# A change to a kernel

A Trainium2 kernel in Tile for eight cores. Each change is traced through the code before it is run; then its result is given, and at the end why.

## The inputs

From the reference program:

~~~python
kernel_name = 'mk_decoder_postln_d1_seqx_r4_93de76'
~~~

The reference program's inputs, by name, type and shape, before any split over the cores:

~~~text
x: bfloat16 [8, 256, 512]
ctx_2048: bfloat16 [8, 256, 512]
L0_attn_Wq: bfloat16 [512, 512]
L0_attn_Wk: bfloat16 [512, 512]
L0_attn_Wv: bfloat16 [512, 512]
L0_attn_Wo: bfloat16 [512, 512]
L0_attn_Wdown: bfloat16 [32, 32]
L0_attn_Wup: bfloat16 [32, 32]
L0_xattn_decay: bfloat16 [1, 16, 1]
L0_ffn_gate_cp: bfloat16 [8134]
L0_ffn_up_cp: bfloat16 [8134]
L0_ffn_down_cp: bfloat16 [8134]
~~~

## The kernel

This version passes the check below.

~~~python
import numpy as np
import ml_dtypes
import concourse.bass as bass
from concourse import mybir
BF = mybir.dt.bfloat16
F32 = mybir.dt.float32
AF = mybir.ActivationFunctionType
OP = mybir.AluOpType
AX = mybir.AxisListType
GROUPS = [list(range(8))]
NC_PTS = 8134
N_W = 1 << 20
STEP = (NC_PTS - 1) / (N_W - 1)
EPS = 1e-5
SC = 2.0 ** -30
RCLAMP = 1e24 * SC
VMAX = float(np.finfo(np.float32).max) / 512 * SC * SC
PAD = 16 + 3 * NC_PTS + 16
def input_shard_spec():
    return {
        "x": (("core_a", "core_b", "hbm"), None, None),
        "ctx_2048": (("core_a", "core_b", "hbm"), None, None),
        "L0_attn_Wq": (("core_a", "core_b"), "hbm"),
        "L0_attn_Wk": (("core_a", "core_b"), "hbm"),
        "L0_attn_Wv": (("core_a", "core_b"), "hbm"),
        "L0_attn_Wo": (("core_a", "core_b"), "hbm"),
    }
def _catmull(f):
    return np.stack([
        0.5 * (-f + 2 * f * f - f ** 3),
        0.5 * (2 - 5 * f * f + 3 * f ** 3),
        0.5 * (f + 4 * f * f - 3 * f ** 3),
        0.5 * (-f * f + f ** 3),
    ])
def _base(r):
    return 1016 * r + (5 * r) // 8 - 2
def _spline_tables():
    p = np.arange(128.0)
    s = (p - 63.5) / 64
    basis = np.stack([s ** 0, s, 2 * s ** 2 - 1, 4 * s ** 3 - 3 * s])
    pinv = np.linalg.pinv(basis.T)
    q = np.arange(8192)
    t0 = 128 * q * STEP
    i0 = np.minimum(np.floor(t0).astype(int), NC_PTS - 2)
    d = t0 - i0
    u = d[None, :] + STEP * p[:, None]
    c0 = np.einsum("kp,jpq->jkq", pinv, _catmull(u))
    c1 = np.einsum("kp,jpq->jkq", pinv, _catmull(u - 1))
    seg0 = np.zeros((5, 4, 8192))
    seg1 = np.zeros((5, 4, 8192))
    seg0[:4] = c0
    seg1[1:] = c1
    high = u >= 1
    first = (d + STEP * 64 < 1) | (i0 >= NC_PTS - 2)
    high[:, i0 >= NC_PTS - 2] = False
    a = np.where(first, seg0, seg1)
    b = np.where(first, seg1 - seg0, seg0 - seg1)
    mask = np.where(first[None], high, ~high)
    table = np.zeros((8, 2, 2, 4, 8, 512), np.float32)
    for r in range(8):
        for half in range(2):
            qq = 1024 * r + 512 * half + np.arange(512)
            t = np.arange(512)
            start = _base(r) + 127 * (4 * half + t // 128) + t % 128
            for o in range(5):
                c = i0[qq] - 1 + o
                live = (np.abs(a[o][:, qq]).sum(0) + np.abs(b[o][:, qq]).sum(0)) > 0
                c = np.clip(c, 0, NC_PTS - 1)
                j = c - start
                assert np.all((j[live] >= 0) & (j[live] < 8)), (r, half, o)
                for kind, co in ((0, a), (1, b)):
                    for k in range(4):
                        tt = t[live]
                        np.add.at(table[r, half, kind, k], (j[live], tt), co[o, k, qq][live])
    table = table.reshape(8, 128, 512)
    lhs = np.zeros((2, 2, 4, 8, 128), np.float32)
    lhs[:] = basis[None, None, :, None, :]
    lhs = lhs.reshape(128, 128).astype(ml_dtypes.bfloat16)
    mask = mask.astype(np.float32).reshape(128, 8, 1024).transpose(1, 0, 2)
    return table.astype(ml_dtypes.bfloat16), lhs, np.ascontiguousarray(mask).astype(np.uint8)
def kernel(tc, ins, outs):
    nc = tc.nc
    PE, DVE, ACT, POOL, SP = nc.tensor, nc.vector, nc.scalar, nc.gpsimd, nc.sync
    x_d = ins["x"]
    ctx_d = ins["ctx_2048"]
    out = outs[0]
    table, basis, mask = _spline_tables()
    bf = ml_dtypes.bfloat16
    tab_d = nc.inline_tensor(table, name="spl_table")
    mask_d = nc.inline_tensor(mask, name="spl_mask")
    cst = np.zeros((128, 580), np.float32)
    cst[:, :128] = np.eye(128)
    cst[:, 128:132] = np.kron(np.eye(4), np.ones((32, 1)))
    kind = np.arange(128)[:, None] // 32 % 2
    cst[:, 324:452] = basis.astype(np.float32) * (kind == 0)
    cst[:, 452:580] = basis.astype(np.float32) * (kind == 1)
    cst[:8, 132:196] = np.tile(np.eye(8), (1, 8))
    cst[:4, 196:324] = np.kron(np.eye(4), np.ones((1, 32)))
    cst_d = nc.inline_tensor(cst.astype(bf), name="consts")
    pad_d = nc.dram_tensor("cp_pad", [PAD], BF)
    scale = float(1.0 / np.sqrt(32.0))
    from contextlib import ExitStack
    with ExitStack() as top:
        sb = top.enter_context(tc.tile_pool(name="sb", bufs=1))
        psS = top.enter_context(tc.tile_pool(name="psS", bufs=3, space=bass.MemoryType.PSUM))
        psA = top.enter_context(tc.tile_pool(name="psA", bufs=2, space=bass.MemoryType.PSUM))
        def bank(shape, dt=F32):
            return psA.tile(shape, dt, name="a", tag="a")
        def two_banks(shape):
            return psS.tile(shape, F32, name="s", tag="s")
        def evac(eng, o, i):
            if eng is ACT:
                ACT.copy(out=o, in_=i)
            else:
                eng.tensor_copy(out=o, in_=i)
        allQK = sb.tile([128, 8, 2, 2, 128], BF, name="allQK")
        allVO = sb.tile([128, 8, 2, 2, 128], BF, name="allVO")
        allGU = [sb.tile([128, 8, 2, 4, 128], BF, name=f"allGU{h}") for h in range(2)]
        allD = sb.tile([128, 8, 1024], BF, name="allD")
        every = [sb.tile([128, 8, 512], BF, name=f"every{t}") for t in range(2)]
        cc = top.enter_context(tc.collective(
            replica_groups=GROUPS, sems=7,
            shared_outs=[allQK[:], allVO[:], allGU[0][:], allGU[1][:], allD[:], every[0][:], every[1][:]]))
        top.enter_context(tc.manual_schedule())
        wqk = sb.tile([128, 2, 256], BF, name="wqk")
        wvo = sb.tile([128, 2, 256], BF, name="wvo")
        c_sb = sb.tile([128, 580], BF, name="c_sb")
        wds = sb.tile([128, 32], BF, name="wds")
        wus = sb.tile([128, 32], BF, name="wus")
        x_sb = sb.tile([128, 2, 512], BF, name="x_sb")
        ctx_sb = sb.tile([128, 2, 512], BF, name="ctx_sb")
        spl_l = (c_sb[:, 324:452], c_sb[:, 452:580])
        dec = sb.tile([4, 4], BF, name="dec")
        cps = [ins[n] for n in ("L0_ffn_gate_cp", "L0_ffn_up_cp", "L0_ffn_down_cp")]
        ident = c_sb[:, 0:128]
        def stacked(w):
            return bass.AP(w.tensor, w.offset, [[0, 4], [32, 32], [1, 32]])
        wd_d, wu_d = ins["L0_attn_Wdown"], ins["L0_attn_Wup"]
        edges = bass.AP(pad_d[:].tensor, 0, [[PAD - 16, 2], [1, 16]])
        POOL.dma_start(out=edges, in_=bass.AP(cps[0][:].tensor, 0, [[0, 2], [1, 16]]))
        tab = sb.tile([128, 512], BF, name="tab")
        msk = sb.tile([128, 1024], mybir.dt.uint8, name="msk")
        cpw = sb.tile([8, 3, 1024], BF, name="cpw")
        def windows(eng, p, m):
            src0 = pad_d[bass.ds(p * 1016 + (p * 5) // 8 + (14 + m * NC_PTS), 1)]
            eng.dma_start(out=cpw[:, m, :].rearrange("j (b s) -> j b s", b=8),
                          in_=bass.AP(src0.tensor, src0.offset, [[1, 8], [127, 8], [1, 128]]))
        def pad_copy(eng, m):
            eng.dma_start(out=pad_d[16 + m * NC_PTS:16 + (m + 1) * NC_PTS], in_=cps[m][:])
        pad_copy(SP, 0)
        ACT.dma_start(out=wds[:], in_=stacked(wd_d[:, :]))
        SP.dma_start(out=wqk[:, 0], in_=ins["L0_attn_Wq"][:, :])
        pad_copy(ACT, 1)
        SP.dma_start(out=wqk[:, 1], in_=ins["L0_attn_Wk"][:, :])
        pad_copy(ACT, 2)
        ACT.dma_start(out=c_sb[:], in_=cst_d[:])
        ACT.dma_start(out=x_sb[:], in_=x_d[0].rearrange("(t p) d -> p t d", p=128))
        pid_sp = SP.partition_id()
        windows(SP, pid_sp, 0)
        windows(SP, pid_sp, 1)
        SP.dma_start(out=wvo[:, 0], in_=ins["L0_attn_Wv"][:, :])
        SP.dma_start(out=wvo[:, 1], in_=ins["L0_attn_Wo"][:, :])
        SP.dma_start(out=ctx_sb[:], in_=ctx_d[0].rearrange("(t p) d -> p t d", p=128))
        with nc.allow_non_contiguous_dma(reason="16 elements"):
            SP.dma_start(out=dec[:], in_=ins["L0_xattn_decay"].rearrange("a (c h) b -> h (a c b)", h=4))
        windows(SP, pid_sp, 2)
        pid = POOL.partition_id()
        POOL.dma_start(out=tab[:], in_=tab_d[bass.ds(pid, 1), :, :].rearrange("a p t -> (a p) t"))
        POOL.dma_start(out=msk[:], in_=mask_d[bass.ds(pid, 1), :, :].rearrange("a p t -> (a p) t"))
        mhalf = sb.tile([128, 1], F32, name="mhalf")
        junk = sb.tile([128, 2], F32, name="junk")
        DVE.memset(mhalf[:], -0.5)
        ACT.activation(out=junk[:, 0:1], in_=mhalf[:], func=AF.Exp)
        ones = sb.tile([128, 128], BF, name="ones")
        DVE.memset(ones[:], 1.0)
        zeros = sb.tile([128, 512], BF, name="zeros")
        DVE.memset(zeros[:], 0.0)
        bdq = sb.tile([128, 128], BF, name="bdq")
        bdu = sb.tile([128, 128], BF, name="bdu")
        DVE.memset(bdq[:], 0.0)
        DVE.memset(bdu[:], 0.0)
        def warm(n, psum, cols=512):
            for _ in range(n):
                PE.matmul(psum, lhsT=ones[:], rhs=zeros[:, 0:cols], start=True, stop=True)
        negm = sb.tile([128, 2, 4, 128], BF, name="negm")
        DVE.memset(negm[:], 0.0)
        v_aug = sb.tile([128, 2, 16, 33], BF, name="v_aug")
        DVE.memset(v_aug[:, :, :, 32:33], 1.0)
        def block_diag(o, src):
            for b in range(4):
                DVE.tensor_copy(out=o[32 * b:32 * b + 32, 32 * b:32 * b + 32], in_=src[32 * b:32 * b + 32, :])
        def fold(w, rhs, dst, eng):
            pw = bank([128, 2, 2, 128])
            for c in range(2):
                for i in range(2):
                    PE.matmul(pw[:, c, i], lhsT=w[:, i, 128 * c:128 * c + 128], rhs=rhs[i], start=True, stop=True)
            evac(eng, dst[:], pw[:])
        warm_tile = two_banks([128, 2, 512])
        warm(4, warm_tile[:, 0])
        block_diag(bdq, wds)
        mineQK = sb.tile([128, 2, 2, 128], BF, name="mineQK")
        fold(wqk, (bdq[:], bdq[:]), mineQK, DVE)
        cc.remote_dma_broadcast_einops(allQK[:], mineQK[:], remote_sem=cc.sems[0], repeat="R p c i o -> S p R c i o")
        cc.wait_inc(cc.sems[0], 16, acquire=[allQK[:]])
        POOL.dma_start(out=wus[:], in_=stacked(wu_d[:, :]))
        mineVO = sb.tile([128, 2, 2, 128], BF, name="mineVO")
        bdv = sb.tile([128, 128], BF, name="bdv")
        bdqT = sb.tile([128, 128], BF, name="bdqT")
        def up_1():
            pt = bank([128, 128], BF)
            PE.transpose(pt[:], bdq[:], ident)
            ACT.copy(out=bdqT[:], in_=pt[:])
        def up_2():
            block_diag(bdu, wus)
            pt = bank([128, 128])
            PE.matmul(pt[:], lhsT=bdqT[:], rhs=bdu[:], start=True, stop=True)
            ACT.copy(out=bdv[:], in_=pt[:])
        def send_vo():
            fold(wvo, (bdv[:], ident), mineVO, ACT)
            cc.remote_dma_broadcast_einops(allVO[:], mineVO[:], remote_sem=cc.sems[1], repeat="R p c i o -> S p R c i o")
            cc.wait_inc(cc.sems[1], 16, acquire=[allVO[:]])
        def across(W, c, i):
            return W[:].rearrange("p (oc h) c i o -> p oc h c i o", h=2)[:, :, c // 2, c % 2, i]
        mineGU = sb.tile([128, 2, 2, 4, 128], BF, name="mineGU")
        mineD = sb.tile([128, 16, 64], BF, name="mineD")
        rep = c_sb[0:8, 132:196]
        prods = {}
        def spline_in(m):
            prods[m] = sb.tile([128, 512], BF, name="prod", bufs=3)
            pr = bank([128, 512])
            for h in range(2):
                PE.matmul(pr[64 * h:64 * h + 64], lhsT=rep, rhs=cpw[:, m, 512 * h:512 * h + 512], start=True, stop=True,
                          tile_position=(0, 64 * h), skip_group_check=True)
            DVE.tensor_tensor(out=prods[m][:], in0=pr[:], in1=tab[:], op=OP.mult)
        ABs = {}
        def spline_1(m, half):
            AB = ABs[m, half] = two_banks([128, 2, 512])
            for kind in range(2):
                lo = 64 * half
                PE.matmul(AB[:, kind], lhsT=spl_l[kind][lo:lo + 64, :], rhs=prods[m][lo:lo + 64, :], start=True, stop=(kind == 1))
        def spline_2(m, half):
            AB = ABs[m, half]
            tmp = sb.tile([128, 512], BF, name="spl_tmp", bufs=3)
            DVE.tensor_tensor(out=tmp[:], in0=AB[:, 1], in1=msk[:, 512 * half:512 * half + 512], op=OP.mult)
            PE.matmul(AB[:, 0], lhsT=ident, rhs=tmp[:], start=False, stop=True)
            ACT.copy(out=mineGU[:, half, m], in_=AB[:, 0].rearrange("p (i c) -> p c i", c=4))
        def down_1(k):
            half, lo = k // 2, 256 * (k % 2)
            AB = ABs[2, k] = bank([128, 2, 256])
            for kind in (1, 0):
                row = 64 * half
                PE.matmul(AB[:, kind], lhsT=spl_l[kind][row:row + 64, :], rhs=prods[2][row:row + 64, lo:lo + 256],
                          start=True, stop=(kind == 1))
        def down_2(k):
            AB = ABs[2, k]
            tmp = sb.tile([128, 256], BF, name="spl_tmp", bufs=3)
            DVE.tensor_tensor(out=tmp[:], in0=AB[:, 1], in1=msk[:, 256 * k:256 * k + 256], op=OP.mult)
            PE.matmul(AB[:, 0], lhsT=ident, rhs=tmp[:], start=False, stop=True)
            ACT.copy(out=mineD[:, :, 16 * k:16 * k + 16], in_=AB[:, 0].rearrange("p (i c) -> p c i", c=16))
        def send_gu(half):
            cc.remote_dma_broadcast_einops(allGU[half][:], mineGU[:, half], remote_sem=cc.sems[2 + half],
                                           repeat="R p m c i -> S p R m c i")
            cc.wait_inc(cc.sems[2 + half], 16, acquire=[allGU[half][:]])
        def send_d():
            cc.remote_dma_broadcast_einops(allD[:].rearrange("p r (c h) -> p r c h", c=16), mineD[:], remote_sem=cc.sems[4],
                                           repeat="R p c h -> S p R c h")
            cc.wait_inc(cc.sems[4], 16, acquire=[allD[:]])
        def transposed(src):
            pt = bank([128, 4, 256], BF)
            for t in range(2):
                for c in range(4):
                    PE.transpose(pt[:, c, 128 * t:128 * t + 128], src[:, t, 128 * c:128 * c + 128], ident)
            return pt
        xT = sb.tile([128, 4, 256], BF, name="xT")
        kv = sb.tile([128, 4, 256], F32, name="kv")
        rT = sb.tile([128, 4, 256], BF, name="rT")
        rC = sb.tile([128, 4, 256], BF, name="rC")
        r1 = sb.tile([128, 2, 512], F32, name="r1")
        decf = sb.tile([128, 4], F32, name="decf")
        def scan_in():
            pt = transposed(ctx_sb)
            ACT.activation(out=kv[:], in_=pt[:], func=AF.Square, scale=float(np.sqrt(SC)))
            pdec = bank([128, 4])
            PE.matmul(pdec[:], lhsT=c_sb[0:4, 196:324], rhs=dec[:], start=True, stop=True)
            DVE.tensor_copy(out=decf[:], in_=pdec[:])
        def scan(c):
            DVE.tensor_tensor_scan(out=rT[:, c], data0=decf[:, c:c + 1].to_broadcast([128, 256]), data1=kv[:, c], initial=0.0,
                                   op0=OP.mult, op1=OP.add)
        def clamp():
            DVE.tensor_scalar(out=rC[:], in0=rT[:], scalar1=-RCLAMP, scalar2=RCLAMP, op0=OP.max, op1=OP.min)
        def scan_out(t):
            pr = bank([128, 512], BF)
            for c in range(4):
                PE.transpose(pr[:, 128 * c:128 * c + 128], rC[:, c, 128 * t:128 * t + 128], ident)
            ACT.activation(out=r1[:, t], in_=pr[:], func=AF.Copy, bias=SC)
        qk = sb.tile([128, 4, 2, 256], BF, name="qk")
        nmT = sb.tile([128, 2, 4, 128], BF, name="nmT")
        yN = sb.tile([128, 2, 512], BF, name="yN")
        yT = sb.tile([128, 4, 256], BF, name="yT")
        def proj(g, eng):
            pp = bank([128, 2, 256])
            for i in range(2):
                for c in range(4):
                    PE.matmul(pp[:, i], lhsT=allQK[:, 2 * g + c // 2, c % 2, i], rhs=xT[:, c, :],
                              start=(c == 0), stop=(c == 3))
            evac(eng, qk[:, g], pp[:])
        def vproj(t, eng):
            pv = bank([128, 512])
            for c in range(4):
                PE.matmul(pv[:].rearrange("p (r o) -> p r o", r=4), lhsT=xT[:, c, 128 * t:128 * t + 128],
                          rhs=across(allVO, c, 0), start=(c == 0), stop=(c == 3))
            evac(eng, v_aug[:, t, :, 0:32], pv[:].rearrange("p (h e) -> p h e", h=16))
        def scores_max(t, gp, hp):
            s = two_banks([128, 2, 2, 256])
            for j in range(2):
                for hl in range(2):
                    lo, g = 64 * hp + 32 * hl, 2 * gp + j
                    PE.matmul(s[:, hl, j], lhsT=qk[lo:lo + 32, g, 0, 128 * t:128 * t + 128], rhs=qk[lo:lo + 32, g, 1, :],
                              start=True, stop=True)
            nm = negm[:, t, 2 * gp:2 * gp + 2].rearrange("p j (h r) -> p h j r", h=4)[:, 2 * hp:2 * hp + 2, :, 0]
            DVE.tensor_reduce(out=nm, in_=s[:], axis=AX.X, op=OP.max, negate=True)
        def max_T(t, gp):
            pn = bank([128, 2, 128], BF)
            for j in range(2):
                PE.transpose(pn[:, j], negm[:, t, 2 * gp + j], ident)
            DVE.tensor_copy(out=nmT[:, t, 2 * gp:2 * gp + 2], in_=pn[:])
        Ps = {}
        ys = {}
        def probs(t, gp, hp):
            st = two_banks([128, 2, 2, 256])
            warm(2 if hp == 0 else 0, st[:, 0].rearrange("p j n -> p (j n)"))
            for j in range(2):
                for kt in range(2):
                    for hl in range(2):
                        lo, g = 64 * hp + 32 * hl, 2 * gp + j
                        PE.matmul(st[:, hl, j, 128 * kt:128 * kt + 128], lhsT=qk[lo:lo + 32, g, 1, 128 * kt:128 * kt + 128],
                                  rhs=qk[lo:lo + 32, g, 0, 128 * t:128 * t + 128], start=True, stop=False)
                    for hl in range(2):
                        lo, g = 64 * hp + 32 * hl, 2 * gp + j
                        PE.matmul(st[:, hl, j, 128 * kt:128 * kt + 128], lhsT=ones[lo:lo + 32, :], rhs=nmT[lo:lo + 32, t, g, :],
                                  start=False, stop=True)
            P = sb.tile([128, 2, 2, 256], BF, name="P", bufs=6)
            ACT.activation(out=P[:], in_=st[:], func=AF.Exp, scale=scale)
            Ps[t, gp, hp] = P
        def values(t, gp):
            y = ys[t, gp] = bank([128, 8, 33])
            warm(2, y[:].rearrange("p h e -> p (h e)"), 264)
            for hp in range(2):
                for j in range(2):
                    for hl in range(2):
                        hh = 4 * j + 2 * hp + hl
                        for kt in range(2):
                            PE.matmul(y[:, hh], lhsT=Ps[t, gp, hp][:, hl, j, 128 * kt:128 * kt + 128], rhs=v_aug[:, kt, 8 * gp + hh, :],
                                      start=(kt == 0), stop=(kt == 1))
        def normalise(t, gp):
            y = ys[t, gp]
            rc = sb.tile([128, 8, 1], F32, name="rc", bufs=2)
            DVE.reciprocal(out=rc[:], in_=y[:, :, 32:33])
            DVE.tensor_tensor(out=yN[:, t, 256 * gp:256 * gp + 256].rearrange("p (h e) -> p h e", h=8), in0=y[:, :, 0:32],
                              in1=rc[:].to_broadcast([128, 8, 32]), op=OP.mult)
        def values_T(t, gp):
            py = bank([128, 2, 128], BF)
            for j in range(2):
                PE.transpose(py[:, j], yN[:, t, 256 * gp + 128 * j:256 * gp + 128 * j + 128], ident)
            ACT.copy(out=yT[:, 2 * gp:2 * gp + 2, 128 * t:128 * t + 128], in_=py[:])
        x2 = sb.tile([128, 2, 512], BF, name="x2")
        x2T = sb.tile([128, 2, 4, 128], BF, name="x2T")
        def ln_stats(src, name):
            st6 = sb.tile([128, 6], F32, name=name + "s6", bufs=2)
            mv = sb.tile([128, 2], F32, name=name + "mv", bufs=2)
            DVE.bn_stats(out=st6[:], in_=src)
            DVE.bn_aggr(out=mv[:], in_=st6[:])
            return mv
        def rsqrt(src, name):
            rs = sb.tile([128, 1], F32, name=name, bufs=2)
            POOL.tensor_tensor(out=rs[:], in0=src, in1=mhalf[:], op=OP.pow)
            return rs
        pos = {}
        def out_proj(t):
            po = pos[t] = bank([128, 512])
            PE.matmul(po[:], lhsT=ident, rhs=x_sb[:, t], start=True, stop=False)
            for g in range(4):
                PE.matmul(po[:].rearrange("p (r o) -> p r o", r=4), lhsT=yT[:, g, 128 * t:128 * t + 128],
                          rhs=across(allVO, g, 1), start=False, stop=(g == 3))
        def norm1(t):
            po = pos[t]
            mv1 = ln_stats(po[:], "l1")
            gt = sb.tile([128, 512], BF, name="gt", bufs=2)
            DVE.scalar_tensor_tensor(out=gt[:], in0=po[:], scalar=mv1[:, 0:1], in1=r1[:, t], op0=OP.subtract, op1=OP.mult)
            e1 = sb.tile([128, 4], F32, name="e1", bufs=2)
            DVE.tensor_scalar(out=e1[:, 0:1], in0=mv1[:, 1:2], scalar1=EPS, scalar2=EPS * SC * SC, op0=OP.add, op1=OP.mult)
            DVE.tensor_scalar(out=e1[:, 1:2], in0=mv1[:, 1:2], scalar1=EPS, scalar2=VMAX, op0=OP.add, op1=OP.mult)
            mv2 = ln_stats(gt[:], "l2")
            return gt, e1, mv2
        def norm2(t, gt, e1, mv2):
            DVE.tensor_tensor(out=e1[:, 2:3], in0=mv2[:, 1:2], in1=e1[:, 0:1], op=OP.add)
            rs = rsqrt(e1[:, 2:3], "rs2")
            DVE.tensor_tensor(out=e1[:, 3:4], in0=mv2[:, 1:2], in1=e1[:, 1:2], op=OP.is_le)
            return gt, e1, mv2, rs
        def norm2_end(t, gt, e1, mv2, rs):
            rm = sb.tile([128, 1], F32, name="rm", bufs=2)
            DVE.tensor_tensor(out=rm[:], in0=rs[:], in1=e1[:, 3:4], op=OP.mult)
            DVE.tensor_scalar(out=x2[:, t], in0=gt[:], scalar1=mv2[:, 0:1], scalar2=rm[:], op0=OP.subtract, op1=OP.mult)
        def x2_T(t):
            pt = bank([128, 4, 128], BF)
            for c in range(4):
                PE.transpose(pt[:, c], x2[:, t, 128 * c:128 * c + 128], ident)
            ACT.copy(out=x2T[:, t], in_=pt[:])
        inter = [sb.tile([128, 16, 128], BF, name=f"inter{t}") for t in range(2)]
        fin = [sb.tile([128, 512], BF, name=f"fin{t}") for t in range(2)]
        def gate_up(t, q4):
            gu = two_banks([128, 2, 4, 128])
            for j in range(4):
                r, half = (4 * q4 + j) % 8, q4 // 2
                for m in range(2):
                    for c in range(4):
                        PE.matmul(gu[:, m, j], lhsT=allGU[half][:, r, m, c], rhs=x2T[:, t, c, :], start=(c == 0), stop=(c == 3))
            si = sb.tile([128, 4, 128], BF, name="si", bufs=3)
            ACT.activation(out=si[:], in_=gu[:, 0], func=AF.Silu)
            DVE.tensor_tensor(out=inter[t][:, 4 * q4:4 * q4 + 4], in0=gu[:, 1], in1=si[:], op=OP.mult)
        def down(pd, t, q4):
            for k in range(4 * q4, 4 * q4 + 4):
                ic = 2 * (k % 8) + k // 8
                rhs = allD[:].rearrange("p r (c h) -> p r c h", c=16)[:, :, ic, :]
                PE.matmul(pd[:].rearrange("p (r h) -> p r h", r=8), lhsT=inter[t][:, k], rhs=rhs, start=False, stop=(k == 15))
        def start_down(t):
            pd = bank([128, 512])
            PE.matmul(pd[:], lhsT=ident, rhs=x2[:, t], start=True, stop=False)
            return pd
        def finish(t, pd):
            mv = ln_stats(pd[:], "l3")
            e3 = sb.tile([128, 1], F32, name="e3", bufs=2)
            DVE.tensor_scalar(out=e3[:], in0=mv[:, 1:2], scalar1=EPS, scalar2=None, op0=OP.add)
            rs = rsqrt(e3[:], "rs3")
            DVE.tensor_scalar(out=fin[t][:], in0=pd[:], scalar1=mv[:, 0:1], scalar2=rs[:], op0=OP.subtract, op1=OP.mult)
            cc.remote_dma_broadcast_einops(every[t][:], fin[t][:], remote_sem=cc.sems[5 + t], repeat="R p f -> S p R f")
            cc.wait_inc(cc.sems[5 + t], 16, acquire=[every[t][:]])
            SP.dma_start(out=out[:, 128 * t:128 * t + 128, :].rearrange("b p d -> p b d"), in_=every[t][:])
        warm(2, warm_tile[:, 0])
        spline_in(0)
        spline_in(1)
        spline_1(0, 0)
        spline_1(1, 0)
        pt = transposed(x_sb)
        spline_2(0, 0)
        DVE.tensor_copy(out=xT[:, 0:2], in_=pt[:, 0:2])
        ACT.copy(out=xT[:, 2:4], in_=pt[:, 2:4])
        up_1()
        spline_1(0, 1)
        spline_2(1, 0)
        up_2()
        spline_1(1, 1)
        spline_2(0, 1)
        send_vo()
        send_gu(0)
        spline_2(1, 1)
        send_gu(1)
        proj(0, ACT)
        proj(1, ACT)
        scores_max(0, 0, 0)
        scores_max(0, 0, 1)
        proj(2, ACT)
        proj(3, ACT)
        scan_in()
        max_T(0, 0)
        probs(0, 0, 0)
        scores_max(0, 1, 0)
        probs(0, 0, 1)
        vproj(0, ACT)
        scan(0)
        scores_max(0, 1, 1)
        vproj(1, ACT)
        scan(1)
        values(0, 0)
        normalise(0, 0)
        max_T(0, 1)
        probs(0, 1, 0)
        scores_max(1, 0, 0)
        scan(2)
        probs(0, 1, 1)
        values_T(0, 0)
        scores_max(1, 0, 1)
        scan(3)
        clamp()
        values(0, 1)
        normalise(0, 1)
        max_T(1, 0)
        probs(1, 0, 0)
        scores_max(1, 1, 0)
        values_T(0, 1)
        scan_out(0)
        probs(1, 0, 1)
        out_proj(0)
        n0 = norm1(0)
        n0 = norm2(0, *n0)
        scores_max(1, 1, 1)
        norm2_end(0, *n0)
        values(1, 0)
        normalise(1, 0)
        x2_T(0)
        max_T(1, 1)
        probs(1, 1, 0)
        probs(1, 1, 1)
        values_T(1, 0)
        ACT.activation(out=junk[:, 1:2], in_=mhalf[:], func=AF.Silu)
        spline_in(2)
        gate_up(0, 0)
        values(1, 1)
        normalise(1, 1)
        down_1(0)
        down_2(0)
        down_1(1)
        gate_up(0, 1)
        down_2(1)
        values_T(1, 1)
        scan_out(1)
        out_proj(1)
        n1 = norm1(1)
        n1 = norm2(1, *n1)
        down_1(2)
        down_2(2)
        down_1(3)
        down_2(3)
        send_d()
        gate_up(0, 2)
        norm2_end(1, *n1)
        gate_up(0, 3)
        x2_T(1)
        gate_up(1, 0)
        pd = start_down(0)
        for q4 in range(4):
            down(pd, 0, q4)
        gate_up(1, 1)
        finish(0, pd)
        gate_up(1, 2)
        pd = start_down(1)
        down(pd, 1, 0)
        down(pd, 1, 1)
        gate_up(1, 3)
        down(pd, 1, 2)
        down(pd, 1, 3)
        finish(1, pd)
~~~

## The check

Each version is built for the chip and then run in the instruction-level simulator with its race detector on. The run must end, and the outputs must be finite and agree with the reference within bounds. A version can fail by a data race, a semaphore race, a deadlock, NaN or inf, wrong values, a read of memory that it has not written, or a refusal by the build. The simulator fills memory that was never written with NaN and refuses most reads of bytes that still belong to an earlier tile. Tile gives a tile its slot at its first write; tiles of one tag take their slots in the order in which the code first writes them, while other ready work may be reordered; a deadlock over slots is found when the kernel is built.

## Change 1, to the kernel above

~~~diff
--- before.py
+++ after.py
@@ -15,7 +15,7 @@
 SC = 2.0 ** -30
 RCLAMP = 1e24 * SC
 VMAX = float(np.finfo(np.float32).max) / 512 * SC * SC
-PAD = 16 + 3 * NC_PTS + 16
+PAD = 3 * (NC_PTS + 16) + 16
 def input_shard_spec():
     return {
         "x": (("core_a", "core_b", "hbm"), None, None),
@@ -136,33 +136,33 @@
         def stacked(w):
             return bass.AP(w.tensor, w.offset, [[0, 4], [32, 32], [1, 32]])
         wd_d, wu_d = ins["L0_attn_Wdown"], ins["L0_attn_Wup"]
-        edges = bass.AP(pad_d[:].tensor, 0, [[PAD - 16, 2], [1, 16]])
-        POOL.dma_start(out=edges, in_=bass.AP(cps[0][:].tensor, 0, [[0, 2], [1, 16]]))
+        edges = bass.AP(pad_d[:].tensor, 0, [[NC_PTS + 16, 4], [1, 16]])
+        POOL.dma_start(out=edges, in_=bass.AP(cps[0][:].tensor, 0, [[0, 4], [1, 16]]))
         tab = sb.tile([128, 512], BF, name="tab")
         msk = sb.tile([128, 1024], mybir.dt.uint8, name="msk")
         cpw = sb.tile([8, 3, 1024], BF, name="cpw")
         def windows(eng, p, m):
-            src0 = pad_d[bass.ds(p * 1016 + (p * 5) // 8 + (14 + m * NC_PTS), 1)]
+            src0 = pad_d[bass.ds(p * 1016 + (p * 5) // 8 + (14 + m * (NC_PTS + 16)), 1)]
             eng.dma_start(out=cpw[:, m, :].rearrange("j (b s) -> j b s", b=8),
                           in_=bass.AP(src0.tensor, src0.offset, [[1, 8], [127, 8], [1, 128]]))
         def pad_copy(eng, m):
-            eng.dma_start(out=pad_d[16 + m * NC_PTS:16 + (m + 1) * NC_PTS], in_=cps[m][:])
+            eng.dma_start(out=pad_d[16 + m * (NC_PTS + 16):(m + 1) * (NC_PTS + 16)], in_=cps[m][:])
         pad_copy(SP, 0)
         ACT.dma_start(out=wds[:], in_=stacked(wd_d[:, :]))
         SP.dma_start(out=wqk[:, 0], in_=ins["L0_attn_Wq"][:, :])
         pad_copy(ACT, 1)
         SP.dma_start(out=wqk[:, 1], in_=ins["L0_attn_Wk"][:, :])
-        pad_copy(ACT, 2)
         ACT.dma_start(out=c_sb[:], in_=cst_d[:])
+        SP.dma_start(out=ctx_sb[:], in_=ctx_d[0].rearrange("(t p) d -> p t d", p=128))
         ACT.dma_start(out=x_sb[:], in_=x_d[0].rearrange("(t p) d -> p t d", p=128))
         pid_sp = SP.partition_id()
         windows(SP, pid_sp, 0)
         windows(SP, pid_sp, 1)
-        SP.dma_start(out=wvo[:, 0], in_=ins["L0_attn_Wv"][:, :])
-        SP.dma_start(out=wvo[:, 1], in_=ins["L0_attn_Wo"][:, :])
-        SP.dma_start(out=ctx_sb[:], in_=ctx_d[0].rearrange("(t p) d -> p t d", p=128))
+        ACT.dma_start(out=wvo[:, 0], in_=ins["L0_attn_Wv"][:, :])
+        ACT.dma_start(out=wvo[:, 1], in_=ins["L0_attn_Wo"][:, :])
         with nc.allow_non_contiguous_dma(reason="16 elements"):
             SP.dma_start(out=dec[:], in_=ins["L0_xattn_decay"].rearrange("a (c h) b -> h (a c b)", h=4))
+        pad_copy(SP, 2)
         windows(SP, pid_sp, 2)
         pid = POOL.partition_id()
         POOL.dma_start(out=tab[:], in_=tab_d[bass.ds(pid, 1), :, :].rearrange("a p t -> (a p) t"))
@@ -196,7 +196,7 @@
                     PE.matmul(pw[:, c, i], lhsT=w[:, i, 128 * c:128 * c + 128], rhs=rhs[i], start=True, stop=True)
             evac(eng, dst[:], pw[:])
         warm_tile = two_banks([128, 2, 512])
-        warm(4, warm_tile[:, 0])
+        warm(5, warm_tile[:, 0])
         block_diag(bdq, wds)
         mineQK = sb.tile([128, 2, 2, 128], BF, name="mineQK")
         fold(wqk, (bdq[:], bdq[:]), mineQK, DVE)
@@ -244,19 +244,25 @@
             DVE.tensor_tensor(out=tmp[:], in0=AB[:, 1], in1=msk[:, 512 * half:512 * half + 512], op=OP.mult)
             PE.matmul(AB[:, 0], lhsT=ident, rhs=tmp[:], start=False, stop=True)
             ACT.copy(out=mineGU[:, half, m], in_=AB[:, 0].rearrange("p (i c) -> p c i", c=4))
-        def down_1(k):
+        def quarter_1(m, k):
             half, lo = k // 2, 256 * (k % 2)
-            AB = ABs[2, k] = bank([128, 2, 256])
+            AB = ABs[m, k] = bank([128, 2, 256])
             for kind in (1, 0):
                 row = 64 * half
-                PE.matmul(AB[:, kind], lhsT=spl_l[kind][row:row + 64, :], rhs=prods[2][row:row + 64, lo:lo + 256],
+                PE.matmul(AB[:, kind], lhsT=spl_l[kind][row:row + 64, :], rhs=prods[m][row:row + 64, lo:lo + 256],
                           start=True, stop=(kind == 1))
-        def down_2(k):
-            AB = ABs[2, k]
-            tmp = sb.tile([128, 256], BF, name="spl_tmp", bufs=3)
+        def quarter_2(m, k):
+            AB = ABs[m, k]
+            tmp = ABs[m, k, "tmp"] = sb.tile([128, 256], BF, name="spl_tmp", bufs=3)
             DVE.tensor_tensor(out=tmp[:], in0=AB[:, 1], in1=msk[:, 256 * k:256 * k + 256], op=OP.mult)
-            PE.matmul(AB[:, 0], lhsT=ident, rhs=tmp[:], start=False, stop=True)
-            ACT.copy(out=mineD[:, :, 16 * k:16 * k + 16], in_=AB[:, 0].rearrange("p (i c) -> p c i", c=16))
+        def quarter_3(m, k):
+            AB = ABs[m, k]
+            PE.matmul(AB[:, 0], lhsT=ident, rhs=ABs[m, k, "tmp"][:], start=False, stop=True)
+            if m < 2:
+                i = 64 * (k % 2)
+                ACT.copy(out=mineGU[:, k // 2, m, :, i:i + 64], in_=AB[:, 0].rearrange("p (i c) -> p c i", c=4))
+            else:
+                ACT.copy(out=mineD[:, :, 16 * k:16 * k + 16], in_=AB[:, 0].rearrange("p (i c) -> p c i", c=16))
         def send_gu(half):
             cc.remote_dma_broadcast_einops(allGU[half][:], mineGU[:, half], remote_sem=cc.sems[2 + half],
                                            repeat="R p m c i -> S p R m c i")
@@ -277,9 +283,7 @@
         rC = sb.tile([128, 4, 256], BF, name="rC")
         r1 = sb.tile([128, 2, 512], F32, name="r1")
         decf = sb.tile([128, 4], F32, name="decf")
-        def scan_in():
-            pt = transposed(ctx_sb)
-            ACT.activation(out=kv[:], in_=pt[:], func=AF.Square, scale=float(np.sqrt(SC)))
+        def decays():
             pdec = bank([128, 4])
             PE.matmul(pdec[:], lhsT=c_sb[0:4, 196:324], rhs=dec[:], start=True, stop=True)
             DVE.tensor_copy(out=decf[:], in_=pdec[:])
@@ -342,9 +346,12 @@
             P = sb.tile([128, 2, 2, 256], BF, name="P", bufs=6)
             ACT.activation(out=P[:], in_=st[:], func=AF.Exp, scale=scale)
             Ps[t, gp, hp] = P
+        def open_y(t, gp):
+            ys[t, gp] = bank([128, 8, 33])
+        def warm_y(t, gp, n):
+            warm(n, ys[t, gp][:].rearrange("p h e -> p (h e)"), 264)
         def values(t, gp):
-            y = ys[t, gp] = bank([128, 8, 33])
-            warm(2, y[:].rearrange("p h e -> p (h e)"), 264)
+            y = ys[t, gp]
             for hp in range(2):
                 for j in range(2):
                     for hl in range(2):
@@ -436,52 +443,56 @@
             cc.remote_dma_broadcast_einops(every[t][:], fin[t][:], remote_sem=cc.sems[5 + t], repeat="R p f -> S p R f")
             cc.wait_inc(cc.sems[5 + t], 16, acquire=[every[t][:]])
             SP.dma_start(out=out[:, 128 * t:128 * t + 128, :].rearrange("b p d -> p b d"), in_=every[t][:])
-        warm(2, warm_tile[:, 0])
+        warm(9, warm_tile[:, 0])
         spline_in(0)
         spline_in(1)
         spline_1(0, 0)
+        pt = transposed(ctx_sb)
+        ACT.activation(out=kv[:], in_=pt[:], func=AF.Square, scale=float(np.sqrt(SC)))
         spline_1(1, 0)
         pt = transposed(x_sb)
         spline_2(0, 0)
         DVE.tensor_copy(out=xT[:, 0:2], in_=pt[:, 0:2])
         ACT.copy(out=xT[:, 2:4], in_=pt[:, 2:4])
         up_1()
-        spline_1(0, 1)
         spline_2(1, 0)
+        decays()
         up_2()
-        spline_1(1, 1)
-        spline_2(0, 1)
         send_vo()
         send_gu(0)
-        spline_2(1, 1)
-        send_gu(1)
         proj(0, ACT)
         proj(1, ACT)
+        scan(0)
+        scan(1)
         scores_max(0, 0, 0)
         scores_max(0, 0, 1)
         proj(2, ACT)
         proj(3, ACT)
-        scan_in()
         max_T(0, 0)
         probs(0, 0, 0)
         scores_max(0, 1, 0)
         probs(0, 0, 1)
         vproj(0, ACT)
-        scan(0)
+        scan(2)
+        vproj(1, ACT)
         scores_max(0, 1, 1)
-        vproj(1, ACT)
-        scan(1)
+        open_y(0, 0)
+        warm_y(0, 0, 2)
         values(0, 0)
         normalise(0, 0)
         max_T(0, 1)
         probs(0, 1, 0)
         scores_max(1, 0, 0)
-        scan(2)
+        quarter_1(0, 2)
+        quarter_2(0, 2)
         probs(0, 1, 1)
+        quarter_3(0, 2)
         values_T(0, 0)
+        scan(3)
         scores_max(1, 0, 1)
-        scan(3)
         clamp()
+        open_y(0, 1)
+        warm_y(0, 1, 3)
         values(0, 1)
         normalise(0, 1)
         max_T(1, 0)
@@ -495,48 +506,61 @@
         n0 = norm2(0, *n0)
         scores_max(1, 1, 1)
         norm2_end(0, *n0)
+        open_y(1, 0)
+        warm_y(1, 0, 6)
         values(1, 0)
         normalise(1, 0)
         x2_T(0)
         max_T(1, 1)
         probs(1, 1, 0)
         probs(1, 1, 1)
+        ACT.activation(out=junk[:, 1:2], in_=mhalf[:], func=AF.Silu)
         values_T(1, 0)
-        ACT.activation(out=junk[:, 1:2], in_=mhalf[:], func=AF.Silu)
+        gate_up(0, 0)
+        quarter_1(0, 3)
+        open_y(1, 1)
+        values(1, 1)
+        quarter_2(0, 3)
+        normalise(1, 1)
         spline_in(2)
-        gate_up(0, 0)
-        values(1, 1)
-        normalise(1, 1)
-        down_1(0)
-        down_2(0)
-        down_1(1)
         gate_up(0, 1)
-        down_2(1)
+        quarter_3(0, 3)
         values_T(1, 1)
         scan_out(1)
         out_proj(1)
         n1 = norm1(1)
+        quarter_1(1, 2)
+        quarter_2(1, 2)
         n1 = norm2(1, *n1)
-        down_1(2)
-        down_2(2)
-        down_1(3)
-        down_2(3)
-        send_d()
-        gate_up(0, 2)
+        quarter_1(1, 3)
+        quarter_2(1, 3)
+        quarter_3(1, 2)
+        quarter_3(1, 3)
+        send_gu(1)
         norm2_end(1, *n1)
-        gate_up(0, 3)
         x2_T(1)
         gate_up(1, 0)
+        for k in range(2):
+            quarter_1(2, k)
+            quarter_2(2, k)
+        gate_up(1, 1)
+        for k in range(2):
+            quarter_3(2, k)
+        for k in range(2, 4):
+            quarter_1(2, k)
+            quarter_2(2, k)
+        gate_up(0, 2)
+        for k in range(2, 4):
+            quarter_3(2, k)
+        send_d()
+        gate_up(0, 3)
+        gate_up(1, 2)
         pd = start_down(0)
         for q4 in range(4):
             down(pd, 0, q4)
-        gate_up(1, 1)
+        gate_up(1, 3)
         finish(0, pd)
-        gate_up(1, 2)
         pd = start_down(1)
-        down(pd, 1, 0)
-        down(pd, 1, 1)
-        gate_up(1, 3)
-        down(pd, 1, 2)
-        down(pd, 1, 3)
+        for q4 in range(4):
+            down(pd, 1, q4)
         finish(1, pd)
~~~

### Trace

1. The diff, hunk by hunk.
 - `PAD` becomes 3·8150+16 = 24466. `edges` has four rows, the region pitch becomes `NC_PTS + 16`, and `windows` and `pad_copy` follow it.
 - DMA queues: `pad_copy(·, 2)` moves to SP after windows 0 and 1. `ctx_sb` moves earlier on SP, and both `wvo` loads move to ACT.
 - The warm counts on `warm_tile` become 5 and 9.
 - `down_1/2` become `quarter_1/2/3(m, k)` on tag `a`, tag `spl_tmp`, `mineGU` and `mineD`.
 - `scan_in` splits into an inline `Square` and `decays`.
 - `values` splits into `open_y`, `warm_y` and `values`, on tag `a`.
 - The main sequence is reordered; `send_gu(1)` and `send_d` move later.

2. DRAM padding. Edge rows start at 0, 8150, 16300 and 24450, each 16 long, so the last element is 24465, inside 24466. `pad_copy` for m=0 writes 16..8149, m=1 writes 8166..16299, m=2 writes 16316..24449. Each has 8134 elements, which equals `cps[m]`. Together these cover every element.

3. Are window reads in bounds and written? For p=0, m=0 the read starts at 14 and ends at 14+7+889+127 = 1037. For p=7 it starts at 7112+4+14 = 7130 and ends at 8153. For m=1, p=7 the end is 16303, and for m=2 it is 24453. The tails now fall into edge rows instead of the next curve, and `edges` writes them with finite gate points. In the table only j for c clipped to 0..8133 gets a coefficient, so the filler is multiplied by zero.

4. Does `pad_copy(SP, 2)` race with windows 0 and 1, traced before it? Window 1 reads at most to 16303, while the copy starts at 16316, so no byte is shared. If the dynamic read is tracked as the whole tensor, the copy only waits for earlier DMAs, which depend on nothing later. `windows(SP, pid_sp, 2)` follows the copy in trace order and shares its bytes, so it gets a true dependency. Queue position alone would not order them, as the Trainium skill's DMA page says; Tile's semaphore does. Closed.

5. Moved loads. `ctx_sb` is written by SP before `transposed(ctx_sb)`. `wvo` is written on ACT's queue before `send_vo`. `dec` is written before `decays()`. `c_sb` supplies `ident` and the constants, loaded by ACT earlier. All names keep their writers. `kv` comes from the inline Square and `decf` from `decays`; both precede `scan(0)`. `clamp()` still follows `scan(3)`, and `scan_out(0)` follows `clamp`.

6. Quarter arithmetic. For k=2: half=1, lo=0, rows 64..127 of `prods[m]`, columns 0..255, mask columns 512..767. For k=3: lo=256, mask 768..1023. The `mineGU` target is `[:, 1, m, :, i:i+64]` with i = 0 and then 64. The source has 256 columns as (i=64, c=4), so both sides are [128,4,64]. The old 512-column form put column 4i+c at [c,i]; column 256 is i=64, so the halves agree. For m=2, columns 16k match the old code.

7. Do the accumulation bits in a quarter survive? `AB` is [128,2,256] fp32, 2048 bytes, one bank. The `for kind in (1, 0)` loop runs kind 1 first and then kind 0 with start=True. The PSUM page says that clears the bank's bits but not its data, so kind 1 stays readable. `quarter_3` then adds with `start=False` on columns whose bits kind 0 set, and nothing writes that bank in between. The `ident` product adds correctly.

8. `values(1,1)` has lost its warm matmuls. Are all columns of y written? hh = 4j+2hp+hl takes 0..7, each [128,33] with kt=0 start=True. Each two-matmul group finishes before the next opens, so a later clear harms nobody. `normalise` reads only those eight heads. Closed.

9. Which spline halves still get made? `spline_1/2` run for (0,0) and (1,0), before `send_gu(0)`. Quarters (0,2), (0,3), (1,2) and (1,3) all precede `send_gu(1)`. Quarters (2,0..3) precede `send_d`. `gate_up(0,2)` and later q4=2,3 calls need `allGU[1]`, and all come after `send_gu(1)`. `gate_up(1,0)` and `gate_up(1,1)` need half 0 only. Every `down` follows `send_d` and its four `gate_up` calls. `send_gu(0)` reads `mineGU[:, 0]`, while later writes go to `[:, 1]`.

10. Slots of tag `s` (3). `warm_tile` ends at `warm(9, ...)`; the two `spline_1` tiles are finished by their `spline_2`. Afterwards each scores, probs or gate tile is consumed within its own call. No pile-up.

11. Slots of tag `a` (2), the tight resource. Through `send_vo` each tile is consumed before two more are written; `transposed(ctx_sb)` is read at once, and `transposed(x_sb)` is followed by `spline_2`, which takes no `a`. `quarter_1(0,2)` is held over `probs(0,1,1)` and closed by `quarter_3(0,2)` before `values_T(0,0)`. `open_y` is followed at once by its first write everywhere.

12. The hard place is `quarter_1(0, 3)`, `values(1, 1)`, `quarter_2(0, 3)`, `normalise(1, 1)`, `spline_in(2)`, `gate_up(0, 1)`, `quarter_3(0, 3)`. The quarter tile and y fill both slots. `spline_in(2)` needs a slot while the quarter tile still awaits `quarter_3`, later on PE. Is there a cycle? y is released by `normalise(1,1)`, whose DVE work depends on earlier PE work only. A scheduler taking slots from a free pool hands y's slot to `pr`. A strict rotation would hand it the quarter's slot and lock, but Tile allocates from the free pool. After `pr` is multiplied, its slot is free, and `quarter_3` frees the other before two more are needed.

13. Later `a` tiles. `po` for t=1 ends in `norm1(1)`. Quarters (1,2) and (1,3) hold both slots, then both `quarter_3` run before `x2_T(1)`. Quarters (2,0) and (2,1) hold both across `gate_up(1,1)`, which uses `s`; the same holds for (2,2) and (2,3) across `gate_up(0,2)`. `pd` then takes one slot at a time. No cycle.

14. SBUF rotations. `prod` has three buffers for three tiles, so `prods[0]` and `prods[1]` survive late use. `spl_tmp` has three, with at most two live. `P` has six; the seventh comes with `probs(1,1,0)`, after `values(0,0)` released its pair.

15. Collectives. Seven semaphores, each with one send and one wait as before. POOL work ahead of `send_gu(1)` includes `rsqrt` of `norm2(1)`, which needs no half-1 data. Every core runs the same order, so no send waits on a later receive. ACT does all Exp before the Silu preload.

16. Forecast: no fault found in addressing, accumulation, ordering or sends. The riskiest new access is `spline_in(2)`'s bank while quarter (0,3) is open, closed by `normalise(1, 1)` freeing y's slot. The remaining risk is a build deadlock there. A pass is expected.

Verdict before the run: it passes the check (chance of passing: 83 in 100).

### Result

The version passed the check.

## Why change 1 passed

A near version produced NaN or inf:

~~~text
concourse.bass_interp.WorkerFailure: Worker process crashed during simulation: 1 (exit code 1)
Worker 1 raised bass_rust.NonfiniteError: cp_pad has 3 nan elements, 0.03662109375%
~~~

From that version to this one:

~~~diff
--- before.py
+++ after.py
@@ -16,5 +16,5 @@
 RCLAMP = 1e24 * SC
 VMAX = float(np.finfo(np.float32).max) / 512 * SC * SC
-PAD = 16 + 3 * NC_PTS + 16
+PAD = 3 * (NC_PTS + 16) + 16
 def input_shard_spec():
     return {
@@ -137,15 +137,15 @@
             return bass.AP(w.tensor, w.offset, [[0, 4], [32, 32], [1, 32]])
         wd_d, wu_d = ins["L0_attn_Wdown"], ins["L0_attn_Wup"]
-        edges = bass.AP(pad_d[:].tensor, 0, [[PAD - 16, 2], [1, 16]])
-        POOL.dma_start(out=edges, in_=bass.AP(cps[0][:].tensor, 0, [[0, 2], [1, 16]]))
+        edges = bass.AP(pad_d[:].tensor, 0, [[NC_PTS + 16, 4], [1, 16]])
+        POOL.dma_start(out=edges, in_=bass.AP(cps[0][:].tensor, 0, [[0, 4], [1, 16]]))
         tab = sb.tile([128, 512], BF, name="tab")
         msk = sb.tile([128, 1024], mybir.dt.uint8, name="msk")
         cpw = sb.tile([8, 3, 1024], BF, name="cpw")
         def windows(eng, p, m):
-            src0 = pad_d[bass.ds(p * 1016 + (p * 5) // 8 + (14 + (m + 1) % 3 * NC_PTS), 1)]
+            src0 = pad_d[bass.ds(p * 1016 + (p * 5) // 8 + (14 + m * (NC_PTS + 16)), 1)]
             eng.dma_start(out=cpw[:, m, :].rearrange("j (b s) -> j b s", b=8),
                           in_=bass.AP(src0.tensor, src0.offset, [[1, 8], [127, 8], [1, 128]]))
         def pad_copy(eng, m):
-            eng.dma_start(out=pad_d[16 + (m + 1) % 3 * NC_PTS:16 + ((m + 1) % 3 + 1) * NC_PTS], in_=cps[m][:])
+            eng.dma_start(out=pad_d[16 + m * (NC_PTS + 16):(m + 1) * (NC_PTS + 16)], in_=cps[m][:])
         pad_copy(SP, 0)
         ACT.dma_start(out=wds[:], in_=stacked(wd_d[:, :]))
~~~

The weakest place is the padding in `pad_d`, because `pad_copy(SP, 2)` now follows `windows(SP, pid_sp, 0)` and `windows(SP, pid_sp, 1)`. Each window reaches past its curve: for p=0 it starts two elements before it, and for p=7 it ends four after it. `edges`, with pitch `NC_PTS + 16` and four rows, writes 16 elements on both sides of every curve before any window is traced. Window 1 ends at 16303, inside the row 16300..16315; curve 2 starts at 16316.

The near version packed the curves and rotated them: `(m + 1) % 3 * NC_PTS` puts curve 0 in region 1 and curve 2 in region 0. Window 0 with p=0 then starts at 14 + 8134 = 8148. Elements 8148 and 8149 are the end of curve 2, not copied yet. Under `[[1, 8], [127, 8], [1, 128]]` the first is read once and the second twice: 3 of 8192, which is the message's 0.03662109375%. The message does not name the DMA; this count makes window 0 likely, and it does not say which partition id worker 1 has.

The rule is the check's: unwritten memory holds NaN. The original kernel packed its curves but copied all three before the windows.

On a chip. No chip run of this version is shown, and a pass in the simulator leaves that open.

The trace in hindsight. The forecast was right. Steps 2 and 3 decided it: four edge rows plus three copies of 8134 cover 0..24465, and the window ends 8153, 16303 and 24453 recount. Step 3 argues only the tails; the heads, such as 8164 and 8165 for m=1, also lie in an edge row, which step 2 covers. Step 4 leaned on an "If" about how a dynamic read is tracked, and step 12 on allocation from the free pool. The pass shows that the build found no slot deadlock around `spline_in(2)`. Step 16 ranked that bank as riskiest, whereas the near run failed on padding.

To carry over. When a copy into a shared padded DRAM buffer is moved after reads of neighbouring regions, compute the first and last address of each read for the extreme core ids, and check that everything outside its own curve was already written.
